# A change to a kernel

A Trainium2 kernel in raw Bass. Each change is traced through the code before it is run; then its result is given, and at the end why.

## The inputs

The reference program's inputs, by name, type and shape:

~~~text
x: float32 [4, 512, 512]
fside_BxS2xS2_0: float32 [4, 512, 512]
ctx_1024: float32 [4, 512, 256]
L0_ffn_gate_w: float32 [8, 512]
L0_ffn_w1: float32 [8, 512, 2048]
L0_ffn_b1: float32 [8, 2048]
L0_ffn_w2: float32 [8, 2048, 512]
L0_ffn_b2: float32 [8, 512]
~~~

## The kernel

This version passes the check below. Parts that the changes do not touch are left out, as marked.

~~~python
from contextlib import ExitStack
import concourse.bass as bass
from concourse import mybir
ALU = mybir.AluOpType
ACT = mybir.ActivationFunctionType
F32 = mybir.dt.float32
F32R = mybir.dt.float32r
BF16 = mybir.dt.bfloat16
U32 = mybir.dt.uint32
AX = mybir.AxisListType
ds = bass.ds
P = 128
# ... lines 13 to 17 left out
def xattn_ffn(
# ... lines 19 to 22 left out
    gate_w: bass.AP,
# ... lines 24 to 28 left out
):
    B, T, D = x.shape
    O = gate_up.shape[1]
    I = ctx_w.shape[2]
    E, _, DFF = w1.shape
    TOPK = 2
    TT = T // P
    KD = D // P
    KI = I // P
    OT = O // P
    H = KD // 2
    NT = B * TT
    FW = 2 * P
    EP = DFF // FW
    PAIRS = TOPK * EP
    NU = PAIRS * 2
    assert O == 2 * I and T == 512 and D == 512 and OT == TT == KD == 4
# ... lines 46 to 52 left out
    with ExitStack() as ctx:
        def sb(name, shape, dt=F32, stack=ctx):
            return stack.enter_context(nc.sbuf_tensor(name, shape, dt))
        def sem(name):
            return ctx.enter_context(nc.semaphore(name))
        def each(name):
            return [sem(f"{name}{b}") for b in range(B)]
        slot = [ctx.enter_context(nc.psum_tensor(f"slot{i}", [P, 2, 512], F32)) for i in range(4)]
# ... lines 61 to 73 stand in the diff
        SCALES = ("x1.0 w1.0 x1.1 w1.1 w1.2 x1.2 x1.3 w1.3 x2.0 w2.0 x2.1 x2.2 "
                  "w2.1 w2.2 x2.3 w2.3").split()
        SLOTS = [uses.split() for uses in SLOT_USES]
        ALL_DRAINED = [len(uses) for uses in SLOTS]
        def place(use):
            for i, uses in enumerate(SLOTS):
                if use in uses:
                    return i, uses.index(use)
        res = sb("res", [P, NT, D])
        N_OP = 14
        B11H, B11L, B21H, B21L, B22H, B22L, T1H, T1L, T3H, T3L, T2H, T2L, T4L, T4H = range(N_OP)
        HI_AT = ((B11H, B21H), (T1L, B22H))
        LO_AT = ((B11L, B21L), (T3L, B22L))
        FULL_AT = ((T2H, T4H), (T1H, T3H))
        ident = sb("ident", [P, P])
        ones = sb("ones", [P, P])
        iota = sb("iota", [P, 2 * E])
        neg_half = sb("neg_half", [P, 4])
        half = sb("half", [P, 4])
# ... lines 93 to 99 stand in the diff
        top_v = sb("top_v", [P, 8])
        top_i = sb("top_i", [P, 8], U32)
# ... lines 102 to 110 stand in the diff
        lexp = sb("lexp", [P, TOPK, NT])
        lden = sb("lden", [P, NT])
        lrec = sb("lrec", [P, NT])
        rw = sb("rw", [P, PAIRS, NT])
        b1_rows = sb("b1_rows", [E * DFF // P, P])
        b1_all = sb("b1_all", [P, E * DFF // P])
# ... lines 117 to 122 stand in the diff
        xf = [sb(f"xf{tp}", [P, N_OP, H * T], F32, early) for tp in range(2)]
        def part(tp, i, n=1):
            return xf[tp][:, i:i + n, :].rearrange("p o t -> p (o t)")
        wv = batch_sb("wv", [P, OT, D])
        cv = batch_sb("cv", [P, OT, I])
        wsc_row = batch_sb("wsc_row", [P, O])
# ... lines 129 to 136 stand in the diff
        crec = batch_sb("crec", [P, KD])
        ratio = batch_sb("ratio", [P, KD])
        sroot = batch_sb("sroot", [P, KD])
        smooth = batch_sb("smooth", [P, 2, KD])
        rmax = batch_sb("rmax", [P, 2, TT])
        scale = batch_sb("scale", [P, 2, TT])
        rscale = batch_sb("rscale", [P, 2, TT])
        gw_rows = wsc_row[0][0:E, :]
        XV_AT = ((B11H, 2), (B21H, 2), (B22H, 2), (T2L, 2))
        XQ_AT = (T2H, T1H, T3H, T2L)
        WQ_AT = (T4H, T1L, T3L, T4L)
        xv = [part(1, i, n).rearrange("p (j d) -> p j d", j=TT) for i, n in XV_AT]
        rows = [part(0, i) for i in XQ_AT]
        xq = [part(0, i).bitcast(BF16).rearrange("p (k t) -> p k t", k=KD) for i in XQ_AT]
        wq = [part(0, i).bitcast(BF16).rearrange("p (k o) -> p k o", k=KD) for i in WQ_AT]
        early.close()
        xo = [sb(f"xo{tp}", [P, N_OP, H, T], F32R) for tp in range(2)]
# ... lines 154 to 156 left out
        raw2 = sb("raw2", [P, 2, D])
# ... lines 158 to 160 left out
        w2_hi = sb("w2_hi", [P, 2, D], F32R)
        w2_lo = sb("w2_lo", [P, 2, D], F32R)
        b2_row = sb("b2_row", [P, TOPK, D])
        h_hi = sb("h_hi", [P, 4, T], F32R)
        h_lo = sb("h_lo", [P, 4, T], F32R)
        e1 = sb("e1", [P, T])
        e2 = sb("e2", [P, T])
        e3 = sb("e3", [P, T])
        hid11 = sb("hid11", [P, T])
# ... lines 170 to 177 left out
        B_OF = ((B11H, B11L), (T2H, T2L), (B21H, B21L), (T3H, T3L), (T1H, T1L), (T4H, T4L), (B22H, B22L))
        consts_ready = sem("consts_ready")
        x_load, w_load, c_load, gw_load = each("x_load"), each("w_load"), each("c_load"), sem("gw_load")
        mom_link = sem("mom_link")
        filled = [sem(f"filled{i}") for i in range(4)]
        drained = [sem(f"drained{i}") for i in range(4)]
        dve_link = sem("dve_link")
        pool_link = sem("pool_link")
        gwt_ps, gwt_ready = sem("gwt_ps"), sem("gwt_ready")
        var_ready, nmr_ready = each("var_ready"), each("nmr_ready")
# ... lines 188 to 190 left out
        rmax_done, scale_done = sem("rmax_done"), sem("scale_done")
        xscale_ready, wscale_ready = each("xscale_ready"), each("wscale_ready")
        xr_ready, wr_ready = each("xr_ready"), each("wr_ready")
        silu_ready, a_ready, res_added = each("silu_ready"), each("a_ready"), each("res_added")
        hi_ready, lo_ready = each("hi_ready"), each("lo_ready")
        res_last, xn_last = sem("res_last"), sem("xn_last")
        part_ready, tok_ready, t4_sum = each("part_ready"), sem("tok_ready"), sem("t4_sum")
        tsum_ready = [sem(f"tsum_ready{tp}") for tp in range(2)]
        thi_ready = [sem(f"thi_ready{tp}") for tp in range(2)]
        t_ready = [sem(f"t_ready{tp}") for tp in range(2)]
        top_ready = sem("top_ready")
# ... lines 202 to 207 stand in the diff
        sums_ready, a_hi_ready, a_ops_ready = sem("sums_ready"), sem("a_hi_ready"), sem("a_ops_ready")
        w2_hi_ready, w2_ready, w2_free = sem("w2_hi_ready"), sem("w2_ready"), sem("w2_free")
        prod_done, e1_ready, comb_ready = sem("prod_done"), sem("e1_ready"), sem("comb_ready")
        hid_ready, h_ready = sem("hid_ready"), sem("h_ready")
        y_ready, y_free = sem("y_ready"), sem("y_free")
        stored = sem("stored")
        x_bank, p_bank, w_bank, y_bank = bank[0], bank[1], bank[2], bank[4:8]
        TILES = ((0, 0), (1, 0), (1, 1), (0, 1))
        TILE_BANK = (x_bank, p_bank, w_bank, x_bank)
        b1_bank = bank[7][:, P:2 * P]
        block = ctx.enter_context(nc.Block())
        @block.sync
        def _(sp):
            def load_x(b):
                sp.dma_start(res[:, b * TT:(b + 1) * TT, :], x_v[b]).then_inc(x_load[b], 16)
            def load_w(b):
                sp.dma_start(wv[b][:, :, :], wt_v[b]).then_inc(w_load[b], 16)
            def load_c(b):
                sp.dma_start(cv[b][:, :, :], cx_v[b]).then_inc(c_load[b], 16)
# ... lines 227 to 238 left out
            sp.wait_ge(top_ready, 1)
            def value_of(k):
                return sp.value_load(top_i[0:1, k:k + 1], min_val=0, max_val=E - 1)
            expert = [value_of(0)]
            def load_w1(p):
                sp.dma_start(raw1[:, :, :], w1_v[ds(expert[p // EP], 1), p % EP].rearrange("e p k f -> (e p) k f")
                             ).then_inc(raw1_load, 16)
            def load_w2(p):
                sp.dma_start(raw2[:, :, :], w2_v[ds(expert[p // EP], 1), p % EP].rearrange("e f r d -> (e f) r d")
                             ).then_inc(raw2_load, 16)
# ... lines 249 to 256 stand in the diff
                sp.wait_ge(a_ops_ready, 7 * p)
                load_w1(p)
                sp.wait_ge(w2_ready, 2 * p)
                load_w2(p)
                sp.wait_ge(raw1_load, 16 * (p + 1))
                sp.sem_inc(raw1_in, 1)
                sp.wait_ge(raw2_load, 16 * (p + 1))
                sp.sem_inc(raw2_in, 1)
            before = TT + (PAIRS - 1) * NT
            for b in range(B - 1):
                sp.wait_ge(y_free, before + (b + 1) * TT)
                sp.dma_start(out_v[b], res[:, b * TT:(b + 1) * TT, :]).then_inc(stored, 16)
            for j in range(TT):
                sp.wait_ge(y_free, before + (B - 1) * TT + j + 1)
                sp.dma_start(out_v[B - 1, :, j, :], res[:, (B - 1) * TT + j, :]).then_inc(stored, 16)
            sp.wait_ge(stored, 16 * (B - 1 + TT))
        @block.gpsimd
        def _(pool):
# ... lines 275 to 280 left out
            g.iota(iota[:, :], pattern=[[0, 2], [1, E]], base=0, channel_multiplier=0,
# ... lines 282 to 286 left out
            def link(ins):
                links[0] += 1
                ins.then_inc(pool_link, 1)
                pool.wait_ge(pool_link, links[0])
            def inv_std(b, c):
                pool.wait_ge(var_ready[b], c)
                link(g.tensor_tensor(rstd[c - 1][b][:, :], var_e[c - 1][b][:, :], neg_half[:, :], ALU.pow))
                g.tensor_tensor(nmr[c - 1][b][:, :], nmean[c - 1][b][:, :], rstd[c - 1][b][:, :], ALU.mult
                                ).then_inc(nmr_ready[b], 1)
# ... lines 296 to 304 left out
            def root(b, c):
                n = KD if c == 1 else KI
                pool.wait_ge(ratio_ready[b], c)
                link(g.tensor_tensor(ratio[b][:, 0:n], clip[b][:, 0, 0:n], crec[b][:, 0:n], ALU.mult))
                link(g.tensor_tensor(sroot[b][:, 0:n], ratio[b][:, 0:n], half[:, 0:n], ALU.pow))
                g.tensor_scalar(smooth[b][:, 1, 0:n], sroot[b][:, 0:n], QEPS, None, ALU.max).then_inc(root_ready[b], 1)
            def smooth_weight(b, c):
                w, n = (wv[b], D) if c == 1 else (cv[b], I)
                pool.wait_ge(srow_ready[b], c)
                for j in range(OT):
                    g.tensor_tensor(w[:, j, :], w[:, j, :], rows[b][:, 0:n], ALU.mult).then_inc(wmul_ready[b], 1)
            def round_weight(b, c):
                w = wv[b] if c == 1 else cv[b]
                pool.wait_ge(wscale_ready[b], c)
                for j in range(OT):
                    g.tensor_scalar(w[:, j, :], w[:, j, :], rscale[b][:, 1, j:j + 1], ROUND, ALU.mult, ALU.add
                                    ).then_inc(wr_ready[b], 1)
            def row_scale(b, c, w):
                pool.wait_ge(rmax_done, ROW_MAXIMA.index("xw"[w] + f"{c}.{b}") + 1)
                g.tensor_scalar(scale[b][:, w, :], rmax[b][:, w, :], QEPS, 1.0 / QMAX, ALU.max, ALU.mult
                                ).then_inc(scale_done, 1)
            def gate_up_product(b, h):
                for j in range(H * h, H * h + H):
                    pool.wait_ge(silu_ready[b], j + 1)
                    g.tensor_tensor(xv[b][:, j, 0:I], xv[b][:, j, 0:I], xv[b][:, j, I:O], ALU.mult
                                    ).then_inc(a_ready[b], 1)
            def add_residual(b, h):
                slot_i, n = place(f"p2.{b}.{h}")
                pool.wait_ge(drained[slot_i], n + 1)
                for j in range(H * h, H * h + H):
                    r = res[:, b * TT + j, :]
                    g.tensor_tensor(r, r, wv[b][:, j, :], ALU.add).then_inc(res_added[b], 1)
            def normalise(b):
                pool.wait_ge(nmr_ready[b], 2)
                for j in range(TT):
                    g.tensor_scalar(xv[b][:, j, :], res[:, b * TT + j, :], rstd[1][b][:, j:j + 1], nmr[1][b][:, j:j + 1],
                                    ALU.mult, ALU.add).then_inc(xn2_ready[b], 1)
# ... lines 342 to 414 left out
            def hid_lo(p, tp, i):
                pool.wait_ge(hid_ready, 8 + 8 * (2 * p + tp) + 2 * i + 2)
                g.tensor_tensor(h_lo[:, i, :], hid[i][:, :], h_hi[:, i, :].bitcast(F32), ALU.subtract
                                ).then_inc(h_ready, 1)
            def weight_sums(p):
                pool.wait_ge(raw1_in, p + 1)
                g.tensor_tensor(S1, A21, A22, ALU.add).then_inc(sums_ready, 1)
                pool.wait_ge(sums_ready, 4 * p + 5)
                g.tensor_tensor(S2, S1, A11, ALU.subtract).then_inc(sums_ready, 1)
                g.tensor_tensor(S3, A11, A21, ALU.subtract).then_inc(sums_ready, 1)
                pool.wait_ge(sums_ready, 4 * p + 6)
                g.tensor_tensor(S4, A12, S2, ALU.subtract).then_inc(sums_ready, 1)
            def weight_lo(p, i):
                pool.wait_ge(a_hi_ready, 7 * p + 7 + i + 1)
                g.tensor_tensor(a_lo[:, i, :, :], A_OF[i], a_hi[:, i, :, :].bitcast(F32), ALU.subtract
                                ).then_inc(a_ops_ready, 1)
            def down_lo(p, n, f):
                pool.wait_ge(w2_hi_ready, 2 * p + 2 + n + 1)
                g.tensor_tensor(w2_lo[:, f, :], raw2[:, f, :], w2_hi[:, f, :].bitcast(F32), ALU.subtract
                                ).then_inc(w2_ready, 1)
            def pair(p, final):
# ... lines 436 to 444 left out
                hid_lo(p, 1, 1)
                hid_lo(p, 1, 2)
                hid_lo(p, 1, 3)
                if not final:
                    weight_lo(p, 3)
                    weight_lo(p, 4)
                    weight_lo(p, 5)
# ... lines 452 to 463 stand in the diff
            for i in range(4):
                hid_lo(0, 1, i)
            for i in range(7):
                weight_lo(0, i)
            down_lo(0, 0, 1)
            down_lo(0, 1, 0)
            with pool.Fori(1, PAIRS - 1) as p:
# ... lines 471 to 473 left out
        def _(pe):
# ... lines 475 to 477 left out
            for k in range(KD):
                last = t.transpose(bank[7][:, k * E:(k + 1) * E], gw_rows[:, k * P:(k + 1) * P], ident[0:E, 0:E])
# ... lines 480 to 513 left out
            def spread(dst, col):
                return t.transpose(dst, col.to_broadcast([P, P]), ident[:, :])
# ... lines 516 to 523 left out
            def rounded_x(b, c, h):
                ps, full = fill(f"xq{c}.{b}.{h}" if c == 1 else f"xq2.{b}")
# ... lines 526 to 531 left out
            def rounded_w(b, c, h):
                w = wv[b] if c == 1 else cv[b]
                ps, full = fill(f"wq{c}.{b}.{h}" if c == 1 else f"wq2.{b}")
# ... lines 535 to 546 left out
            def product(b, c, h):
                n = KD if c == 1 else KI
                for k in range(n // H):
                    emptied(f"xq{c}.{b}.{k}" if c == 1 else f"xq2.{b}")
                    emptied(f"wq{c}.{b}.{k}" if c == 1 else f"wq2.{b}")
# ... lines 552 to 565 left out
            def normed2(b, h):
                ps, full = fill(f"y.{b}.{h}")
                for j in range(TT):
                    if b == B - 1 and j >= H:
# ... lines 570 to 576 left out
            def router(b):
                ps, full = fill(f"r.{b}")
                n = 0
                for h in range(KD // H):
                    pe.wait_ge(lo_ready[b], h + 1)
                    hi, lo = HI_AT[b % 2][h], LO_AT[b % 2][h]
                    for k in range(H):
                        for rows_used, v in ((2 * E, hi), (E, lo)):
                            last = t.matmul(ps[0:rows_used, 0, :], gwt[:, H * h + k, 0:rows_used],
                                            xo[b // 2][:, v, k, :], start=(n == 0), stop=(n == 2 * KD - 1),
                                            skip_group_check=True)
                            n += 1
                last.then_inc(full, 1)
            def expert_sums():
                pe.wait_ge(tok_ready, 1)
                ps, full = fill("e")
                for k in range(KD):
                    last = t.matmul(ps[:, 0, 0:E], tok_total[:, k:k + 1].to_broadcast([P, P]), gwt_full[:, k, :],
                                    start=(k == 0), stop=(k == KD - 1))
                last.then_inc(full, 1)
            def logit_columns(b):
                pe.wait_ge(drained[1], ALL_DRAINED[1])
                emptied(f"r.{b}")
                for j in range(TT):
                    at = (b * TT + j) * 2 * E
                    last = t.transpose(bank[3][:, at:at + 2 * E], logits[:, b, j * P:j * P + P],
                                       ident[0:2 * E, 0:2 * E])
                last.then_inc(logcol_ps, 1)
# ... lines 605 to 630 left out
            product(0, 1, 0)
# ... lines 632 to 634 left out
            product(0, 1, 1)
# ... lines 636 to 638 left out
            product(1, 1, 0)
            product(1, 1, 1)
# ... lines 641 to 648 left out
            product(2, 1, 0)
            product(2, 1, 1)
# ... lines 651 to 657 left out
            product(3, 1, 0)
            smooth_rows(1, 2)
            product(3, 1, 1)
# ... lines 661 to 664 left out
            product(0, 2, 0)
            product(0, 2, 1)
# ... lines 667 to 674 left out
            product(1, 2, 0)
            product(1, 2, 1)
            rounded_w(2, 2, 0)
            product(2, 2, 0)
            product(2, 2, 1)
            rounded_x(3, 2, 0)
            scale_row(3, 2)
            rounded_w(3, 2, 0)
            normed2(0, 0)
            product(3, 2, 0)
            product(3, 2, 1)
            normed2(0, 1)
            normed2(1, 0)
            normed2(1, 1)
            normed2(2, 0)
# ... lines 690 to 700 stand in the diff
                if first and i in T_ORDER:
                    pe.wait_ge(t_ready[tp], T_ORDER.index(i) + 1)
                hi, lo = B_OF[i]
                n = 0
                for k in range(H):
                    for a, v in ((a_hi, hi), (a_hi, lo), (a_lo, hi)):
                        last = t.matmul(dst, a[:, i, k, :], xo[tp][:, v, k, :], start=(start and n == 0),
                                        stop=(n == 3 * H - 1), skip_group_check=True)
# ... lines 709 to 781 left out
                    pe.wait_ge(drained[3], ALL_DRAINED[3])
                down(0, tp, 0, 0, 0, True)
                down(0, tp, 0, 1, 1, False)
                last = down(0, tp, 1, 2, 1, True)
                if tp == 1:
                    last.then_inc(w2_free, 1)
                down(0, tp, 1, 3, 0, False)
            up_tile(0, 0)
# ... lines 790 to 797 stand in the diff
            for n in range(4):
                up_tile(1, n)
            first_downs(1)
            pe.wait_ge(hid_ready, 8 + 16)
            pair(1, True, False)
            with pe.Fori(2, PAIRS - 1) as p:
                pair(p, False, False)
            pair(PAIRS - 1, False, True)
        @block.scalar
        def _(act):
            s = nc.scalar
            def normalise(b, c):
                act.wait_ge(nmr_ready[b], c)
                for j in range(H if c == 2 and b == B - 1 else TT):
                    s.activation(xv[b][:, j, :], res[:, b * TT + j, :], ACT.Identity, bias=nmr[c - 1][b][:, j:j + 1],
                                 scale=rstd[c - 1][b][:, j:j + 1]).then_inc(xn_ready[b] if c == 1 else xn2_ready[b], 1)
            sums = [0]
            def summed(ins):
                sums[0] += 1
                ins.then_inc(mom_link, 1)
                act.wait_ge(mom_link, sums[0])
            def moments(b, c):
                if c == 1:
                    act.wait_ge(x_load[b], 16)
                for j in range(TT):
                    if c == 2:
                        act.wait_ge(res_added[b], j + 1)
                    ins = s.activation(xv[b][:, j, :], res[:, b * TT + j, :], ACT.Identity,
                                       accum_out=mv[b][:, j, 0:1])
                summed(ins)
                summed(s.mul(nmean[c - 1][b][:, :], mv[b][:, :, 0], -1.0 / D))
                for j in range(TT):
                    ins = s.activation(xv[b][:, j, :], res[:, b * TT + j, :], ACT.Square,
                                       bias=nmean[c - 1][b][:, j:j + 1], accum_out=mv[b][:, j, 1:2])
                summed(ins)
                s.activation(var_e[c - 1][b][:, :], mv[b][:, :, 1], ACT.Copy, bias=LN_EPS, scale=1.0 / D
# ... lines 834 to 838 left out
            def keep_smooth_row(b, c):
                n = D if c == 1 else I
                ps, _ = drain(f"r{c}.{b}")
                s.copy(rows[b][:, 0:n], ps[:, 1, 0:n]).then_inc(srow_ready[b], 1)
            def round_x(b, c):
                n = D if c == 1 else I
# ... lines 845 to 848 left out
            def integers_x(b, c, h):
                act.wait_ge(wmul_ready[b], OT * c)
                ps, empty = drain(f"xq{c}.{b}.{h}" if c == 1 else f"xq2.{b}")
                s.activation(xq[b][:, H * h:H * h + H, :], ps[:, :, :], ACT.Copy, bias=-ROUND).then_inc(empty, 1)
            def integers_w(b, c, h):
                ps, empty = drain(f"wq{c}.{b}.{h}" if c == 1 else f"wq2.{b}")
# ... lines 855 to 858 left out
            def gate(b, h):
                i, n = place(f"p1.{b}.{h}")
# ... lines 861 to 863 left out
            def keep_full(b, h):
                ps, empty = drain(f"y.{b}.{h}")
                for k in range(H):
                    ins = s.activation(part(b // 2, FULL_AT[b % 2][h])[:, k * T:(k + 1) * T], ps[:, k, :], ACT.Copy,
                                       accum_out=tok_sum[:, H * h + k, b:b + 1])
                ins.then_inc(empty, 1)
            def keep_summed(b, h):
                ps, empty = drain(f"y.{b}.{h}")
                act.wait_ge(part_ready[b], 1)
                s.copy(part(b // 2, FULL_AT[b % 2][h]), ps[:, :, :].rearrange("p k t -> p (k t)")).then_inc(empty, 1)
            def keep_hi(b, h):
                i, n = place(f"y.{b}.{h}")
                act.wait_ge(drained[i], n + 1)
                s.copy(whole(b // 2, HI_AT[b % 2][h]), part(b // 2, FULL_AT[b % 2][h])).then_inc(hi_ready[b], 1)
            def operand_hi(tp, at, sums):
                hi, lo = at
                act.wait_ge(tsum_ready[tp], sums)
                s.copy(whole(tp, hi), part(tp, lo)).then_inc(thi_ready[tp], 1)
            def keep_logits(b):
                ps, empty = drain(f"r.{b}")
                s.copy(logits[:, b, :], ps[0:2 * E, 0, :]).then_inc(empty, 1)
# ... lines 885 to 890 left out
            act.dma_start(gw_rows, gate_w).then_inc(gw_load, 16)
# ... lines 892 to 894 left out
            def first_weights(lo, hi):
                if lo == 0:
                    act.sem_inc(hid_ready, 8)
                    act.sem_inc(e1_ready, 2)
                for i in range(lo, hi):
                    if i == 0:
                        act.wait_ge(raw1_top, 16)
                    if i == 1:
                        act.wait_ge(raw1_load, 16)
                    plain_hi(i)
            def first_down_weights():
                act.wait_ge(raw2_load, 16)
                down_hi(1)
                down_hi(0)
# ... lines 909 to 975 left out
            keep_full(1, 0)
            keep_full(1, 1)
            keep_hi(1, 0)
            keep_hi(1, 1)
            keep_hi(0, 0)
            keep_hi(0, 1)
            normalise(3, 2)
# ... lines 983 to 1001 stand in the diff
                s.activation(hid[i][:, :], src, ACT.Gelu_apprx_tanh, bias=bias).then_inc(hid_ready, 1)
            def first_bias():
                act.wait_ge(b1_ready, 1)
                s.copy(b1_now[:, :], b1_col[:, 0:2]).then_inc(b1_ready, 1)
            def gelu_tile(tp, n):
                if n == 0:
                    act.wait_ge(b1_ready, 2)
# ... lines 1009 to 1021 left out
            def pair(p, first, final):
                for tp in range(2):
# ... lines 1024 to 1032 left out
                    if tp == 0:
                        s.copy(b1_now[:, :], b1_col[:, ds(2 * p, 2)]).then_inc(b1_ready, 1)
# ... lines 1035 to 1040 left out
                    if first and tp == 0:
                        operand_hi(1, (T2H, T2L), 4)
# ... lines 1043 to 1052 left out
                    if first and tp == 0:
                        operand_hi(1, (T1H, T1L), 4)
                        operand_hi(1, (T4H, T4L), 4)
                    for i in (4, 5, 6):
                        next_hi(i)
                    if refill:
                        act.wait_ge(raw2_in, p + 1)
                        act.wait_ge(w2_free, p + 1)
                        down_hi(1)
                        act.wait_ge(y_ready, 16 * p + 16)
# ... lines 1063 to 1068 stand in the diff
            operand_hi(0, (T2H, T2L), 4)
            operand_hi(0, (T3H, T3L), 4)
            operand_hi(0, (T1H, T1L), 4)
            operand_hi(0, (T4H, T4L), 4)
            for n in range(4):
                gelu_tile(1, n)
            later_weights()
            pair(1, True, False)
# ... lines 1077 to 1080 left out
        def _(dve):
            v = nc.vector
            chain = [0]
            def link(ins):
                chain[0] += 1
                ins.then_inc(dve_link, 1)
                dve.wait_ge(dve_link, chain[0])
            dve.wait_ge(gwt_ps, 1)
            g_ps = bank[7][:, 0:KD * E].rearrange("p (k e) -> p k e", e=E)
            link(v.tensor_copy(gwt[:, :, 0:E], g_ps))
            v.tensor_copy(gwt_full[:, :, :], g_ps)
            v.tensor_copy(b1_all[:, :], b1_bank)
            v.tensor_tensor(gwt[:, :, E:2 * E], g_ps, gwt[:, :, 0:E].bitcast(F32), ALU.subtract).then_inc(gwt_ready, 1)
# ... lines 1094 to 1100 left out
            def moments(b, c):
                if c == 1:
                    dve.wait_ge(x_load[b], 16)
                for j in range(TT):
                    if c == 2 and b == B - 1 and j >= H:
# ... lines 1106 to 1108 left out
                    ins = v.bn_stats(stats[b][:, j, :], res[:, b * TT + j, :])
                link(ins)
                for j in range(TT):
                    ins = v.bn_aggr(mv[b][:, j, :], stats[b][:, j, :])
                link(ins)
                v.tensor_scalar(nmean[c - 1][b][:, :], mv[b][:, :, 0], -1.0, None, ALU.mult)
                v.tensor_scalar(var_e[c - 1][b][:, :], mv[b][:, :, 1], LN_EPS, None, ALU.add).then_inc(var_ready[b], 1)
            def abs_max(dst, src):
                return v.tensor_reduce(dst, src, AX.X, ALU.max, apply_absolute_value=True)
# ... lines 1118 to 1142 left out
            def scale_x(b, c):
                i, n = place(f"r{c}.{b}")
                dve.wait_ge(drained[i], n + 1)
                row_max(b, xv[b][:, :, 0:D if c == 1 else I], 0)
            def smooth_x(b, c):
                n = D if c == 1 else I
                dve.wait_ge(srow_ready[b], c)
                ps, empty = drain(f"r{c}.{b}")
                row = ps[:, 0:1, 0:n].to_broadcast([P, TT, n])
                m = xv[b][:, :, 0:n]
                v.tensor_tensor(m, m, row, ALU.mult).then_inc(empty, 1)
# ... lines 1154 to 1156 left out
            def dequant(b, c, h):
# ... lines 1158 to 1160 left out
                for j in range(H):
                    ins = v.scalar_tensor_tensor(out=dst[:, H * h + j, :], in0=ps[:, j, :],
                                                 scalar=scale[b][:, 0, H * h + j:H * h + j + 1], in1=wsc_row[b][:, :],
                                                 op0=ALU.mult, op1=ALU.mult)
                ins.then_inc(empty, 1)
            def keep_lo(b, h):
                dve.wait_ge(hi_ready[b], h + 1)
                tp, p = b // 2, b % 2
                v.tensor_tensor(whole(tp, LO_AT[p][h]), part(tp, FULL_AT[p][h]),
                                whole(tp, HI_AT[p][h]).bitcast(F32), ALU.subtract).then_inc(lo_ready[b], 1)
            def difference(tp, n, dst, a, c, op=ALU.subtract):
                v.tensor_tensor(part(tp, dst), part(tp, a), part(tp, c), op).then_inc(tsum_ready[tp], 1)
                dve.wait_ge(tsum_ready[tp], n)
            def last_operands(tp):
                difference(tp, 1, T2L, T3H, T1H)
                difference(tp, 2, T2L, T2L, T2H, ALU.add)
# ... lines 1177 to 1182 left out
            def fourth_operand(tp):
                v.tensor_tensor(part(tp, T4L), part(tp, T4H), part(tp, T2L), ALU.subtract).then_inc(t4_sum, 1)
                dve.wait_ge(t4_sum, tp + 1)
            def operand_lo(tp, n):
                hi, lo = ((T2H, T2L), (T3H, T3L), (T1H, T1L), (T4H, T4L))[n]
                dve.wait_ge(thi_ready[tp], n + 1)
                v.tensor_tensor(whole(tp, lo), part(tp, lo), whole(tp, hi).bitcast(F32), ALU.subtract
                                ).then_inc(t_ready[tp], 1)
            def normalise_last():
                b = B - 1
                dve.wait_ge(nmr_ready[b], 2)
                for j in range(H, TT):
                    v.tensor_scalar(xv[b][:, j, :], res[:, b * TT + j, :], rstd[1][b][:, j:j + 1],
                                    nmr[1][b][:, j:j + 1], ALU.mult, ALU.add).then_inc(xn_last, 1)
            def add_last_residual():
                emptied(f"p2.{B - 1}.1")
                for j in range(H, TT):
                    r = res[:, (B - 1) * TT + j, :]
                    v.tensor_tensor(r, r, wv[B - 1][:, j, :], ALU.add).then_inc(res_last, 1)
            def token_sums(b):
                ps, _ = drain(f"y.{b}.1")
                v.tensor_reduce(tok_sum[:, H:2 * H, b], ps[:, :, :], AX.X, ALU.add).then_inc(part_ready[b], 1)
            def token_total():
                for b in range(B):
# ... lines 1207 to 1210 left out
                v.tensor_reduce(tok_total[:, :], tok_sum[:, :, :], AX.X, ALU.add).then_inc(tok_ready, 1)
            def choose_experts():
                ps, empty = drain("e")
                v.tensor_copy(sum_row[:, :], ps[:, 0, 0:E]).then_inc(empty, 1)
                emptied("e")
                link(v.max(top_v[:, :], sum_row[:, :]))
                v.max_index(top_i[:, :], top_v[:, :], sum_row[:, :]).then_inc(top_ready, 1)
            def pick_experts():
                dve.wait_ge(top_ready, 1)
# ... lines 1220 to 1237 stand in the diff
                    link(v.tensor_tensor(picked[:, :, 0:E], rows_of,
                                         onehot[:, k:k + 1, 0:E].to_broadcast([P, 2 * EP, E]), ALU.mult))
                    link(v.tensor_reduce(b1_col[:, 2 * k * EP:2 * (k + 1) * EP], picked[:, :, 0:E], AX.X, ALU.add))
                dve.sem_inc(b1_ready, 1)
            def first_weights(lo, hi):
                for i in range(lo, hi):
                    dve.wait_ge(a_hi_ready, i + 1)
                    v.tensor_tensor(a_lo[:, i, :, :], A_PLAIN[i], a_hi[:, i, :, :].bitcast(F32), ALU.subtract
                                    ).then_inc(a_ops_ready, 1 if i < 3 else 4)
            def first_down_weights():
                dve.wait_ge(raw2_load, 16)
                for n, f in enumerate((1, 0)):
                    dve.wait_ge(w2_hi_ready, n + 1)
                    v.tensor_tensor(w2_lo[:, f, :], raw2[:, f, :], w2_hi[:, f, :].bitcast(F32), ALU.subtract
                                    ).then_inc(w2_ready, 1)
# ... lines 1253 to 1346 left out
            row_inverse(3, 2, 0)
            scale_w(3, 2)
            row_inverse(3, 2, 1)
            dequant(2, 2, 0)
            dequant(2, 2, 1)
            moments(1, 2)
            dequant(3, 2, 0)
            dequant(3, 2, 1)
# ... lines 1355 to 1379 stand in the diff
                    v.tensor_tensor(lexp[:, k, :], lpow[:, :], is_top[:, k, :], ALU.max)
                link(v.tensor_scalar(lden[:, :], lpow[:, :], 1.0, None, ALU.add))
                link(v.reciprocal(lrec[:, :], lden[:, :]))
                for k in range(TOPK):
                    ins = v.tensor_tensor(rw[:, k * EP:(k + 1) * EP, :], lexp[:, k:k + 1, :].to_broadcast([P, EP, NT]),
                                          lrec[:, :].unsqueeze(1).to_broadcast([P, EP, NT]), ALU.mult)
                link(ins)
            def bias_rows(p):
                dve.wait_ge(y_free, TT + NT * p + 2 * TT)
                for k in range(TOPK):
                    r = res[:, ds(p, 1), :].rearrange("p o d -> p (o d)")
                    weight = rw[:, k * EP, ds(p, 1)]
                    v.scalar_tensor_tensor(out=r, in0=b2_row[:, k, :], scalar=weight, in1=r,
                                           op0=ALU.mult, op1=ALU.add).then_inc(dve_link, 1)
                    dve.wait_ge(dve_link, chain[0] + TOPK * p + k + 1)
            def outputs_of(p, tp, s):
                for j in range(TT):
                    n = (2 * tp + s) * TT + j
                    dve.wait_ge(y_ready, NT * p + n + 1)
                    r = res[:, n, :]
                    v.scalar_tensor_tensor(out=r, in0=y_bank[j][:, :],
                                           scalar=rw[:, ds(p, 1), n:n + 1].rearrange("p a b -> p (a b)"),
                                           in1=r, op0=ALU.mult, op1=ALU.add).then_inc(y_free, 1)
            def outputs(p, tp):
                outputs_of(p, tp, 0)
                outputs_of(p, tp, 1)
            def pair(p, first, final):
                for tp in range(2):
                    q = 2 * p + tp
                    def combine(dst, src, other):
                        v.tensor_tensor(dst[:, :], src, other[:, :], ALU.add).then_inc(comb_ready, 1)
# ... lines 1411 to 1424 left out
                    dve.wait_ge(prod_done, 7 * q + 7)
                    combine(e2, w_bank, e2)
                    if first and tp == 0:
                        operand_lo(1, 0)
                        operand_lo(1, 1)
                    if tp == 1:
                        bias_rows(p)
                    outputs(p, tp)
# ... lines 1433 to 1445 stand in the diff
            operand_lo(0, 3)
            last_operands(1)
            fourth_operand(1)
            dve.wait_ge(b2_load, 16 * TOPK)
            bias_rows(0)
            outputs(0, 1)
            pair(1, True, False)
            with dve.Fori(2, PAIRS - 1) as p:
# ... lines 1454 to 1457 left out
_OUT = (4, 512, 512)
def kernel(**inputs):
# ... lines 1460 to 1464 left out
    for name in _INS:
        a = np.ascontiguousarray(inputs[name])
        arrays[f"in_{name}"] = a
        args.append(nc.dram_tensor(f"in_{name}", a.shape, mybir.dt.from_np(a.dtype), kind="ExternalInput").ap())
    args.append(nc.dram_tensor("out_x", _OUT, F32, kind="ExternalOutput").ap())
# ... lines 1470 to 1472 left out
~~~

## The check

Each version is built for the chip and then run in the instruction-level simulator with its race detector on. The run must end, and the outputs must be finite and agree with the reference within bounds. A version can fail by a data race, a semaphore race, a deadlock, NaN or inf, wrong values, a read of memory that it has not written, or a refusal by the build. The simulator fills memory that was never written with NaN and refuses most reads of bytes that still belong to an earlier tile.

## Change 1, to the kernel above

~~~diff
--- before.py
+++ after.py
@@ -61,13 +61,13 @@
         bank = [slot[i // 2][:, i % 2, :] for i in range(8)]
         SLOT_USES = (
             ("x.0.1 c.0 xq1.2.1 a.0 p1.2.1 s1.3 p1.3.1 wq2.0 p2.0.0 r2.2 s2.1 r2.3 p2.1.0 xq2.3 y.0.0 y.0.1 y.3.0 "
-             "r.0 "),
+             "r.1 "),
             ("x.1.1 r1.0 w.3.1 x.2.0 s1.0 xq1.0.0 wq1.0.0 x.3.1 xq1.1.0 p1.0.1 r1.3 s1.2 c.3 a.1 wq1.3.1 p1.3.0 "
-             "a.2 s2.0 p2.0.1 y.3.1 r.3 "),
+             "a.2 s2.0 p2.0.1 y.3.1 "),
             ("w.0.0 x.0.0 w.1.1 w.2.0 c.1 x.2.1 x.3.0 r1.2 wq1.1.1 s1.1 p1.1.1 xq1.2.0 xq1.3.0 xq1.3.1 xq2.1 xq2.2 "
-             "s2.2 p2.1.1 p2.2.1 wq2.3 p2.3.0 y.1.1 y.2.0 r.1 "),
+             "s2.2 p2.1.1 p2.2.1 wq2.3 p2.3.0 y.1.1 y.2.0 r.0 "),
             ("w.0.1 w.1.0 x.1.0 w.2.1 w.3.0 c.2 r1.1 xq1.0.1 wq1.0.1 p1.0.0 wq1.1.0 xq1.1.1 p1.1.0 wq1.2.0 wq1.2.1 "
-             "p1.2.0 r2.0 wq1.3.0 r2.1 xq2.0 a.3 wq2.1 wq2.2 p2.2.0 s2.3 p2.3.1 y.1.0 y.2.1 e r.2 "),
+             "p1.2.0 r2.0 wq1.3.0 r2.1 xq2.0 a.3 wq2.1 wq2.2 p2.2.0 s2.3 p2.3.1 y.1.0 y.2.1 e "),
         )
         ROW_MAXIMA = ("x1.0 w1.0 x1.1 w1.1 x1.2 w1.2 x1.3 w1.3 x2.0 w2.0 x2.1 w2.1 "
                       "x2.2 w2.2 x2.3 w2.3").split()
@@ -93,7 +93,11 @@
         euler = sb("euler", [P, NT])
         gwt = sb("gwt", [P, KD, 2 * E], F32R)
         gwt_full = sb("gwt_full", [P, KD, E])
-        logits = sb("logits", [2 * E, B, T])
+        logits = sb("logits", [2 * E, 2, T])
+        gate_row = sb("gate_row", [P, TOPK, D])
+        between = sb("between", [P, 2 * E])
+        ldot = sb("ldot", [P, NT])
+        ldiff = sb("ldiff", [P, NT])
         tok_sum = sb("tok_sum", [P, KD, B])
         tok_total = sb("tok_total", [P, KD])
         sum_row = sb("sum_row", [P, E])
@@ -102,9 +106,6 @@
         top_f = sb("top_f", [P, 8])
         onehot = sb("onehot", [P, TOPK, 2 * E])
         picked = sb("picked", [P, NT, 2 * E])
-        lk = sb("lk", [P, TOPK, NT])
-        lmin = sb("lmin", [P, NT])
-        lmax = sb("lmax", [P, NT])
         lsub = sb("lsub", [P, NT])
         lpow = sb("lpow", [P, NT])
         is_top = sb("is_top", [P, TOPK, NT])
@@ -117,6 +118,8 @@
         gelu_warm = sb("gelu_warm", [P, 1])
         b1_col = sb("b1_col", [P, NU])
         b1_now = sb("b1_now", [P, 2])
+        late_rstd = [sb(f"late_rstd{b}", [P, TT]) for b in range(B)]
+        late_nmean = [sb(f"late_nmean{b}", [P, TT]) for b in range(B)]
         early = ExitStack()
         def batch_sb(name, shape, dt=F32):
             return [sb(f"{name}{b}", shape, dt, early) for b in range(B)]
@@ -129,8 +132,8 @@
         stats = batch_sb("stats", [P, TT, 6])
         mv = batch_sb("mv", [P, TT, 2])
         var_e = [batch_sb(f"var_e{c}_", [P, TT]) for c in (1, 2)]
-        rstd = [batch_sb(f"rstd{c}_", [P, TT]) for c in (1, 2)]
-        nmean = [batch_sb(f"nmean{c}_", [P, TT]) for c in (1, 2)]
+        rstd = [batch_sb("rstd1_", [P, TT]), late_rstd]
+        nmean = [batch_sb("nmean1_", [P, TT]), late_nmean]
         nmr = [batch_sb(f"nmr{c}_", [P, TT]) for c in (1, 2)]
         peak = [batch_sb("peak_x", [P, 2, KD]), batch_sb("peak_a", [P, 2, KI])]
         clip = batch_sb("clip", [P, 2, KD])
@@ -202,6 +205,7 @@
         logcol_ps, lsub_ready, lexp_ready = sem("logcol_ps"), sem("lsub_ready"), sem("lexp_ready")
         raw1_load, raw2_load = sem("raw1_load"), sem("raw2_load")
         raw1_top = sem("raw1_top")
+        gate_load, gate_ready = sem("gate_load"), sem("gate_ready")
         b1_load, b2_load = sem("b1_load"), sem("b2_load")
         b1_ready = sem("b1_ready")
         raw1_in, raw2_in = sem("raw1_in"), sem("raw2_in")
@@ -249,8 +253,10 @@
             first = w1_v[ds(expert[0], 1), 0].rearrange("e p k f -> (e p) k f")
             sp.dma_start(raw1[:, 0:H, :], first[:, 0:H, :]).then_inc(raw1_top, 16)
             sp.dma_start(raw1[:, H:KD, :], first[:, H:KD, :]).then_inc(raw1_load, 16)
+            expert.append(value_of(1))
+            for k in range(TOPK):
+                sp.dma_start(gate_row[:, k, :], gate_w[ds(expert[k], 1), :].to_broadcast([P, D])).then_inc(gate_load, 16)
             load_w2(0)
-            expert.append(value_of(1))
             for k in range(TOPK):
                 sp.dma_start(b2_row[:, k, :], b2[ds(expert[k], 1), :].to_broadcast([P, D])).then_inc(b2_load, 16)
             for p in range(1, PAIRS):
@@ -452,12 +458,17 @@
                     weight_lo(p, 6)
                     down_lo(p, 0, 1)
                     down_lo(p, 1, 0)
+            def gate_difference():
+                pool.wait_ge(gate_load, 16 * TOPK)
+                g.tensor_tensor(gate_row[:, 0, :], gate_row[:, 0, :], gate_row[:, 1, :], ALU.subtract
+                                ).then_inc(gate_ready, 1)
             def token_power():
                 pool.wait_ge(lsub_ready, 1)
                 g.tensor_tensor(lpow[:, :], euler[:, :], lsub[:, :], ALU.pow).then_inc(lexp_ready, 1)
+            gate_difference()
             hid_lo(0, 0, 0)
+            token_power()
             hid_lo(0, 0, 1)
-            token_power()
             hid_lo(0, 0, 2)
             hid_lo(0, 0, 3)
             weight_sums(0)
@@ -690,11 +701,9 @@
             normed2(2, 1)
             normed2(3, 0)
             normed2(3, 1)
+            expert_sums()
             router(1)
-            expert_sums()
             router(0)
-            router(2)
-            router(3)
             def strassen(p, tp, i, dst, start, first):
                 if tp == 0:
                     pe.wait_ge(a_ops_ready, 7 * p + i + 1)
@@ -790,8 +799,6 @@
             up_tile(0, 1)
             logit_columns(0)
             logit_columns(1)
-            logit_columns(2)
-            logit_columns(3)
             up_tile(0, 2)
             up_tile(0, 3)
             first_downs(0)
@@ -983,19 +990,15 @@
             keep_full(2, 0)
             keep_full(3, 0)
             keep_summed(2, 1)
+            keep_summed(3, 1)
             keep_hi(2, 0)
             keep_hi(2, 1)
-            keep_summed(3, 1)
             keep_hi(3, 0)
-            keep_hi(3, 1)
-            keep_logits(0)
             keep_logits(1)
             first_weights(0, 2)
             first_weights(2, 4)
             s.activation(gelu_warm[:, :], half[:, 0:1], ACT.Gelu_apprx_tanh)
-            keep_logits(2)
-            keep_logits(3)
-            first_down_weights()
+            keep_logits(0)
             def gelu(p, i, f, src):
                 bias = b1_now[:, f:f + 1]
                 s.activation(h_hi[:, i, :], src, ACT.Gelu_apprx_tanh, bias=bias).then_inc(hid_ready, 1)
@@ -1063,6 +1066,8 @@
                         down_hi(0)
             first_bias()
             gelu_tile(0, 0)
+            first_down_weights()
+            keep_hi(3, 1)
             gelu_tile(0, 1)
             gelu_tile(0, 2)
             gelu_tile(0, 3)
@@ -1220,18 +1225,30 @@
                 link(v.tensor_copy(top_f[:, :], top_i[:, :]))
                 for k in range(TOPK):
                     link(v.tensor_scalar(onehot[:, k, :], iota[:, :], top_f[:, k:k + 1], None, ALU.is_equal))
+            def router_dots(b):
+                dve.wait_ge(nmr_ready[b], 2)
+                dve.wait_ge(gate_ready, 1)
+                for j in range(TT):
+                    n = b * TT + j
+                    product = part(1, (T2L, T4L)[j // 2])[:, (j % 2) * D:(j % 2) * D + D]
+                    ins = v.scalar_tensor_tensor(out=product, in0=res[:, n, :], scalar=nmean[1][b][:, j:j + 1],
+                                                 in1=gate_row[:, 0, :], op0=ALU.add, op1=ALU.mult,
+                                                 accum_out=ldot[:, n:n + 1])
+                link(ins)
+                link(v.tensor_tensor(ldiff[:, b * TT:b * TT + TT], ldot[:, b * TT:b * TT + TT], rstd[1][b][:, :],
+                                     ALU.mult))
             def pick_logits():
-                dve.wait_ge(logcol_ps, B)
-                cols = bank[3][:, 0:2 * NT * E].rearrange("p (n e) -> p n e", e=2 * E)
-                for k in range(TOPK):
-                    link(v.tensor_tensor(picked[:, :, :], cols,
-                                         onehot[:, k:k + 1, :].to_broadcast([P, NT, 2 * E]), ALU.mult))
-                    link(v.tensor_reduce(lk[:, k, :], picked[:, :, :], AX.X, ALU.add))
-                v.tensor_tensor(lmin[:, :], lk[:, 0, :], lk[:, 1, :], ALU.min)
-                link(v.tensor_tensor(lmax[:, :], lk[:, 0, :], lk[:, 1, :], ALU.max))
-                v.tensor_tensor(lsub[:, :], lmin[:, :], lmax[:, :], ALU.subtract).then_inc(lsub_ready, 1)
-                v.tensor_tensor(is_top[:, 0, :], lk[:, 0, :], lk[:, 1, :], ALU.is_ge)
-                link(v.tensor_tensor(is_top[:, 1, :], lk[:, 1, :], lk[:, 0, :], ALU.is_ge))
+                dve.wait_ge(logcol_ps, 2)
+                cols = bank[3][:, 0:NT * E].rearrange("p (n e) -> p n e", e=2 * E)
+                link(v.tensor_tensor(between[:, :], onehot[:, 0, :], onehot[:, 1, :], ALU.subtract))
+                link(v.tensor_tensor(picked[:, 0:NT // 2, :], cols,
+                                     between[:, :].unsqueeze(1).to_broadcast([P, NT // 2, 2 * E]), ALU.mult))
+                link(v.tensor_reduce(ldiff[:, 0:NT // 2], picked[:, 0:NT // 2, :], AX.X, ALU.add))
+            def logit_maxima():
+                v.scalar_tensor_tensor(out=lsub[:, :], in0=ldiff[:, :], scalar=-1.0, in1=ldiff[:, :],
+                                       op0=ALU.mult, op1=ALU.min).then_inc(lsub_ready, 1)
+                v.tensor_scalar(is_top[:, 0, :], ldiff[:, :], 0.0, None, ALU.is_ge)
+                link(v.tensor_scalar(is_top[:, 1, :], ldiff[:, :], 0.0, None, ALU.is_le))
             def pick_bias():
                 rows_of = b1_all[:, :].rearrange("p (e u) -> p u e", e=E)
                 for k in range(TOPK):
@@ -1355,25 +1372,26 @@
             moments(2, 2)
             add_last_residual()
             moments(3, 2)
-            keep_lo(0, 0)
+            normalise_last()
             keep_lo(1, 0)
-            normalise_last()
             token_sums(2)
-            keep_lo(1, 1)
             token_sums(3)
             token_total()
+            keep_lo(1, 1)
+            choose_experts()
+            keep_lo(0, 0)
             keep_lo(0, 1)
-            choose_experts()
+            pick_experts()
+            pick_bias()
+            first_weights(0, 2)
+            first_weights(2, 4)
+            router_dots(2)
+            first_down_weights()
+            router_dots(3)
+            pick_logits()
+            logit_maxima()
             keep_lo(2, 0)
             keep_lo(2, 1)
-            keep_lo(3, 0)
-            keep_lo(3, 1)
-            first_weights(0, 2)
-            first_weights(2, 4)
-            pick_experts()
-            pick_bias()
-            first_down_weights()
-            pick_logits()
             def token_weights():
                 dve.wait_ge(lexp_ready, 1)
                 for k in range(TOPK):
@@ -1433,13 +1451,15 @@
                     if first and tp == 0:
                         operand_lo(1, 2)
                         operand_lo(1, 3)
-            last_operands(0)
-            fourth_operand(0)
             token_weights()
             outputs_of(0, 0, 0)
+            keep_lo(3, 0)
+            keep_lo(3, 1)
+            last_operands(0)
+            outputs_of(0, 0, 1)
+            fourth_operand(0)
             middle_operands(0, 3)
             middle_operands(0, 4)
-            outputs_of(0, 0, 1)
             operand_lo(0, 0)
             operand_lo(0, 1)
             operand_lo(0, 2)
~~~

### Trace

Step 1. Hunks in order.
- SLOT_USES: r.1 ends slot 0, slot 1 ends at y.3.1, r.0 ends slot 2, slot 3 ends at e. r.2 and r.3 are gone.
- Buffers: logits shrinks to [2E,2,T]; gate_row, between, ldot, ldiff are added; lk, lmin, lmax are removed.
- late_rstd and late_nmean leave the early stack. Semaphores gate_load and gate_ready are added.
- SP: value_of(1) and two gate_row loads move ahead of load_w2(0).
- Pool: gate_difference is added; token_power moves before hid_lo(0,0,1).
- PE: expert_sums goes first; router(2), router(3), logit_columns(2) and (3) are removed.
- ACT: keep_summed(3,1) earlier, keep_logits reordered, first_down_weights and keep_hi(3,1) after gelu_tile(0,0).
- DVE: router_dots and logit_maxima added, pick_logits rewritten, keep_lo(2,*) and keep_lo(3,*) later, last_operands(0) later.

Step 2. Do the slots agree with the issue order? Slot 3 takes y.2.1 then e; slot 0 y.3.0 then r.1; slot 2 y.2.0 then r.0. PE issues normed2 through (3,1), then e, r.1, r.0. Each previous use is drained by keep_full(3,0), keep_full(2,0) or keep_summed(2,1). The use positions match.

Step 3. Space: logits loses 4096 bytes per partition and gate_row adds 2*512*4 = 4096. The rest is some tens of bytes, so the growth is small.

Step 4. Are late_rstd and late_nmean written before router_dots? inv_std writes `rstd[c - 1][b]` and then raises nmr_ready; `dve.wait_ge(nmr_ready[b], 2)` closes rstd. nmean precedes var_ready, on which inv_std waits, so it is covered too. Being outside the early stack, later weights do not overwrite them.

Step 5. Gate path. Two loads add 32 to gate_load, and `pool.wait_ge(gate_load, 16 * TOPK)` waits for 32, the full count. The DMA page of the Trainium skill counts data as landed only at the full increment, and 32 is the full sum of both. gate_ready then reaches DVE. SP depends only on top_ready, which choose_experts raises earlier on DVE.

Step 6. Scratch of router_dots: `part(1, (T2L, T4L)[j // 2])` is indices 11 and 12, the bytes of xv[3]. Could PE still read xv[3] for normed2(3,*)? token_sums(3) drains y.3.1 on DVE beforehand, and matmuls complete in program order by the TensorE page of the Trainium skill. The reads are over. last_operands(1) writes T2L later on the same engine, after links.

Step 7. Arithmetic. The dot of (x - mean) with gate0 - gate1, times rstd, is l0 - l1. For batches 0 and 1, pick_logits reads columns 0:NT*E, eight groups of 2E; logit_columns writes at = 0 to 7 times 2E. logcol_ps reaches 2. lsub = min(-d, d) = -|d|; is_top is d >= 0 and d <= 0. The signs agree. Only one PSUM input is used, and all other operands are SBUF fp32.

Step 8. Is there a cycle? ACT first_down_weights follows gelu_tile(0,0), which needs up_tile(0,0) and b1_ready. pick_bias precedes DVE first_weights, so b1_ready arrives. DVE first_down_weights then gets w2_hi_ready. pick_logits needs logit_columns(1), after up_tile(0,1). Pool waits hid_ready >= 10, which is gelu tile 0, then lsub_ready. Nothing on the way to lsub_ready needs hid_lo(0,0,1). No cycle on the printed lines.

Step 9. Removed blocks and their waits. router(2) and router(3) ran `pe.wait_ge(lo_ready[b], h + 1)` for h = 0 and 1. That was PE's printed acquisition of the hi and lo halves of batches 2 and 3, all of xo[1]: B11H/B11L, B21H/B21L, T1L/T3L, B22H/B22L. lo_ready is waited on in no other printed line.

Step 10. Who reads xo[1] next? `for n in range(4): up_tile(1, n)` follows first_downs(0) directly. The printed operand wait, `if first and i in T_ORDER: pe.wait_ge(t_ready[tp], ...)`, is for T sums, not for these halves. The body of up_tile is left out, so a wait there cannot be read either way.

Step 11. Is there another order? DVE now runs keep_lo(2,0), keep_lo(2,1), token_weights, outputs_of(0,0,0), keep_lo(3,0), keep_lo(3,1). first_downs(0) can at most learn, through y_free for reused y banks, that outputs_of(0,0,0) ran; that covers batch 2. The increment at j = 3 of outputs_of(0,0,0) takes y_free past that group before keep_lo(3,0) starts.

PE may then finish the second down group and enter up_tile(1,0) and up_tile(1,1). TILES gives s = 1 at n = 2, so up_tile(1,2) would read batch 3's T3L and B22L. DVE has no printed increment between keep_lo(3,1) and that read for which PE is shown waiting, other than lo_ready[3].

Step 12. Does the h_ready or hid_ready chain cover it? ACT keep_hi(3,1) precedes gelu_tile(0,1), so first_downs(0), needing the later hidden rows, orders B22H. It does not order the DVE writes of T3L and B22L. Those writes are two subtractions over 1024 elements each, normally early, but a race needs only a missing order.

Step 13. Remaining moves. last_operands(0) keeps its tsum counts 1 and 2, middle_operands 3 and 4, and operand_hi waits for 4 afterwards. Bank 3 is not in TILE_BANK, and DVE reads it after logcol_ps. These close.

Step 14. The printed lines leave one hole: the lo_ready[3] waits left with router(3), while keep_lo(3,*) moved behind outputs_of(0,0,0). up_tile(1,2) and up_tile(1,3) would read lo halves that nothing printed orders after their DVE writes. The forecast is a data race on xo[1], uncertain because up_tile is left out; a wait there would make the version pass.

Verdict before the run: it fails with a data race (chance of passing: 47 in 100).

### Result

The version passed the check.

## Why change 1 passed

A near version failed with a data race:

~~~text
RaceCondition: Single-core race (core 0)
WRITE(dotted) without proper synchronization with prior op WRITE(dotted) which is DVE instruction #192, but this WRITE is only synchronized with DVE instructions through #187.
[cut]
~~~

From that version to this one:

~~~diff
--- before.py
+++ after.py
@@ -96,5 +96,4 @@
         logits = sb("logits", [2 * E, 2, T])
         gate_row = sb("gate_row", [P, TOPK, D])
-        dotted = sb("dotted", [P, D])
         between = sb("between", [P, 2 * E])
         ldot = sb("ldot", [P, NT])
@@ -1232,5 +1231,6 @@
                 for j in range(TT):
                     n = b * TT + j
-                    ins = v.scalar_tensor_tensor(out=dotted[:, :], in0=res[:, n, :], scalar=nmean[1][b][:, j:j + 1],
+                    product = part(1, (T2L, T4L)[j // 2])[:, (j % 2) * D:(j % 2) * D + D]
+                    ins = v.scalar_tensor_tensor(out=product, in0=res[:, n, :], scalar=nmean[1][b][:, j:j + 1],
                                                  in1=gate_row[:, 0, :], op0=ALU.add, op1=ALU.mult,
                                                  accum_out=ldot[:, n:n + 1])
~~~

The fragile place is the discarded elementwise output of `router_dots`. Its four `scalar_tensor_tensor` instructions per batch run with no wait between them; only the last goes through `link(ins)`. The deciding rule comes from the message: even on DVE alone, a second write to the same bytes must be synchronized with the first.

In the near version all four wrote `dotted[:, :]`. The message shows a `WRITE(dotted)` following DVE instruction #192 while synchronized only through #187; the pair is likely two consecutive trips of that loop.

Here `part(1, (T2L, T4L)[j // 2])[:, (j % 2) * D:(j % 2) * D + D]` gives j = 0 and 1 columns 0:512 and 512:1024 of T2L, and j = 2 and 3 the same halves of T4L. Each part holds H * T = 1024 columns, so the four writes are disjoint. `ldot[:, n:n + 1]` is also a new column each trip. The next batch reuses the bytes only after `link(ins)` and the linked `ldiff` multiply.

The borrowed bytes are `xv[3]`. PE's reads for `normed2(3, 1)` end before `token_sums(3)` drains y.3.1, which DVE runs earlier. `last_operands(1)` overwrites T2L only later. The run is a simulator pass; nothing was run on a chip.

The trace in hindsight. Step 6 asked only whether PE could still read `xv[3]` and whether `last_operands(1)` writes T2L later. It never compared the four DVE writes with each other, although `ins = v.scalar_tensor_tensor(out=product` sits in a loop with one link after it. Working out `(T2L, T4L)[j // 2]` and `(j % 2) * D` for j = 0 to 3 would have shown four disjoint halves, the point on which this version stands.

Steps 9 to 14 noted that the removed routers held the printed `lo_ready` waits, then treated the lack of another printed wait as a hole, while step 10 admitted that the body of `up_tile` is not shown. The pass shows those reads ordered in this run; the ordering line is not printed. The suspicion should have stayed open rather than become the forecast.

Step 9 also calls the named parts "all of xo[1]"; they are 8 of its 14 parts.

To carry over. When a loop issues unlinked instructions whose full output is only scratch, work out the output range for every trip and check that the ranges are disjoint, with a link before any range is reused. The checker reports unsynchronized overlapping writes even when both are on DVE.
